# A change to a kernel

A Trainium2 kernel in raw Bass. Each change is traced through the code before it is run; then its result is given, and at the end why.

## The inputs

From the reference program:

~~~python
kernel_name = 'mk_decoder_preln_d1_seqx_r8_6f096d'
~~~

The reference program's inputs, by name, type and shape:

~~~text
x: float32 [4, 256, 256]
ctx_1024: float32 [4, 256, 128]
L0_attn_attn_norm_w: float32 [256]
L0_attn_ffn_norm_w: float32 [256]
L0_attn_qkv_w: float32 [768, 256]
L0_attn_o_w: float32 [256, 256]
L0_attn_ffn_up_w: float32 [1024, 256]
L0_attn_ffn_down_w: float32 [256, 512]
L0_xattn_Wq: float32 [128, 128]
L0_xattn_bq: float32 [128]
L0_xattn_Wk: float32 [128, 128]
L0_xattn_bk: float32 [128]
L0_ffn_w_gate: float32 [1024, 256]
L0_ffn_w_up: float32 [1024, 256]
L0_ffn_w_down: float32 [256, 1024]
~~~

## The kernel

This version passes the check below. Parts that the changes do not touch are left out, as marked.

~~~python
from contextlib import ExitStack
import numpy as np
import concourse.bass as bass
from concourse import mybir
F32 = mybir.dt.float32
BF16 = mybir.dt.bfloat16
I16 = mybir.dt.int16
ALU = mybir.AluOpType
ACT = mybir.ActivationFunctionType
AX = mybir.AxisListType
P = 128
B, S, H = 4, 256, 256
CTX = 128
TOK = B * S
TILES = TOK // P
# ... lines 16 to 21 stand in the diff
FC = FF // P
EPS = 1e-5
QMIN = 1e-5
QMAX = 127.0
ROUND = 1.5 * 2.0**23
WORD = 0x4000
ROUND_WORD = ROUND + WORD
MASKED = -1e30
TERNARY = [("qkv", HC, 3 * H), ("o", HC, H), ("down", IC, H), ("gate", HC, FF), ("up", HC, FF), ("down2", FC, H)]
STAGE_SLOTS = 2
STAGE_COLS = 2048
R = 2
VR = 3
STAGES = {
# ... lines 36 to 41 left out
    "project_qkv": ("pe", 0.65, ["z_turned"], []),
    "rope": ("dve", 1.33, ["project_qkv"], [("rope_add", R)]),
    "v_out": ("act", 0.35, ["project_qkv"], [("v_write", R)]),
    "rope_add": ("pool", 1.38, ["rope"], [("turn_qk", R)]),
    "v_write": ("sp", 0.8, ["v_out"], []),
# ... lines 47 to 60 stand in the diff
    "turn_c": ("pe", 0.1, ["quant_c"], []),
    "c_turned": ("act", 0.25, ["turn_c"], [("project_o", R)]),
    "project_o": ("pe", 0.22, ["c_turned"], []),
    "add_o": ("dve", 0.39, ["project_o", "scale_c", "centre1"], []),
    "square": ("act", 0.38, ["add_o"], []),
    "rstd2": ("pool", 1.5, ["square"], []),
    "turn_h": ("pe", 0.22, ["add_o"], []),
# ... lines 68 to 120 left out
    "store": ("sp", 0.7, ["add_out"], []),
}
FIRST_NEEDS = {"project_qkv": [("qkv_clip", 0), ("qkv_clip", 1)],
               "scale_c": [("weight_scale", 1)], "scale_a": [("weight_scale", 2)],
               "scale_f": [("weight_scale", 4)], "scale_q": [("weight_scale", 5)],
               "project_o": [("weight_out", 0)], "ffn_down": [("weight_out", 1)],
               "gate_0": [("weight_out", 3)], "ffn_down2": [("weight_out", 4)], "ffn_gate": [("fold", 0)],
               "weigh1": [("loaded", "first")], "turn_z": [("loaded", "first")], "rope": [("loaded", "rope")],
               "scores": [("loaded", "mask"), ("mask_k", 0)], "spread_v": [("clear", 0)], "rotate": [("loaded", "had")],
               "half_paired": [("weight_out", 4)]}
WARM_UP = 14
# ... lines 132 to 138 stand in the diff
               "turn_u_0": ["u_copied"], "turn_u_1": ["u_paired"],
               "hadamard_0": ["half_copied"], "hadamard_1": ["half_paired"], "ffn_down2": ["add_out"],
               "weight_sum": ["weight_scale"], "context_qk": ["context_bias", "context_bias"],
               "energy": ["energy_sum"]}
LAST_EMPTIES = {readers[k]: (name, k) for name, readers in EMPTIED_BY.items() for k in range(len(readers))
                if readers[k] not in ("context", "gated", "add_down", "weight_scale", "context_bias",
                                      "energy_sum")}
GROUPS = [(0, 1), (1, 4), (4, TILES)]
def group_of(t):
    return next(i for i, (first, after_last) in enumerate(GROUPS) if t < after_last)
TILE_LAG = 5.25
WEIGHT_RANK = [33.5, 59, -1, 32, -2.5, 161.5]
CONTEXT_RANK = -8
URGENT = {"stats1": 78, "weigh1": 24.5, "centre1": -214, "quant_z": -6, "turn_z": -71.5, "z_turned": -39,
          "project_qkv": 161, "rope": -2.5, "rope_add": 2, "v_write": 5.5, "spread_v": 199, "qk_turned": -19,
          "mask_k": 7.5, "scores": 123, "shift": 9.5, "exp": -18, "turn_p": 124.5, "p_turned": 106.5,
          "apply_p": -27, "context": -76.5, "quant_c": 26.5, "turn_c": -214, "c_turned": 2,
          "project_o": 40.5, "add_o": 6, "square": -11, "rstd2": -39.5, "turn_h": -5, "h_turned": -22,
# ... lines 157 to 166 left out
FOLD_RANK = 0.5
TABLE_LOAD = 1.3
TABLE_RANK = 620.0
def table_of(name):
    return "exp" if name in ("exp", "energy_exp") else "silu" if name.startswith("silu") else None
# ... lines 172 to 178 stand in the diff
    for k, (name, (engine, cost, needs, readers)) in enumerate(STAGES.items()):
        if name in EMPTIED_BY:
            last = set(EMPTIED_BY[name])
            readers = readers + [x for s in last.union(*(STAGES[l][2] for l in last)) - {name}
                                 if name in STAGES[s][2] or s in last for x in STAGES[s][3]]
        for t in range(TILES) if name != "mask_k" else (0,):
# ... lines 185 to 187 left out
    for t in range(TILES):
        i = group_of(t)
        nodes["stats1", t][2].append(("loaded", f"tokens{i}"))
        nodes["centre1", t][2].append(("rstd1", i))
        nodes["quant_z", t][2].append(("scale1", i))
        nodes["rope", t][2].append(("scale_z", i))
        nodes["v_out", t][2].append(("scale_z", i))
        nodes["mix", t][2].extend(("att_turned", 2 * (t // 2) + i) for i in range(2))
    for i, (first, after_last) in enumerate(GROUPS):
        n, rank = after_last - first, TILE_LAG * first
        nodes["norm1", i] = ("pool", 0.6 + 0.15 * n, [("stats1", t) for t in range(first, after_last)],
                             rank + URGENT.get("norm1", 0))
        nodes["rstd1", i] = ("pool", 1.1 + 0.2 * n, [("norm1", i)], rank + URGENT.get("rstd1", 0))
        nodes["scale1", i] = ("dve", 0.75, [("norm1", i)] + [("weigh1", t) for t in range(first, after_last)],
                              rank + URGENT.get("scale1", 0))
        nodes["scale_z", i] = ("pool", 0.26, [("scale1", i), ("weight_scale", 0)],
                               rank + URGENT.get("scale_z", 0))
    nodes["spread_k", 0] = ("sp", 0.01, [("qk_turned", 0)], nodes["spread_k", 0][3])
# ... lines 206 to 212 stand in the diff
    for c in range(HC):
        nodes["qkv_round", c] = ("dve", 0.45, [("weight_scale", 0)], WEIGHT_RANK[0])
        nodes["qkv_out", c] = ("act", 0.70, [("qkv_round", c)], WEIGHT_RANK[0])
        nodes["qkv_clip", c] = ("dve", 0.30, [("qkv_out", c)], WEIGHT_RANK[0])
    for i, (_, c, m) in enumerate(TERNARY):
        rank, n = WEIGHT_RANK[i], c * m / 1000
        if i < STAGE_SLOTS:
            free = [("loaded", f"weight{2 * i}")]
        else:
            j = i - STAGE_SLOTS
            free = [("weight_load", j)]
            nodes["weight_load", j] = ("sp", 0.7, [("weight_out", j - 1)] if j else [("qkv_out", 1)], rank)
        nodes["weight_abs", i] = ("act", 0.22 + (0.83 * n if i else 0.65), free, rank)
# ... lines 226 to 244 stand in the diff
    nodes = graph()
    order = {e: [] for e in ("pe", "act", "dve", "pool", "sp")}
    held = [(None, 0)] * BANKS
    taken = {}
    free_at = dict.fromkeys(order, 0.0) | FREE_AT
    end = {("loaded", what): time for what, time in LOADED.items()}
# ... lines 251 to 253 left out
    while any(waiting.values()):
        for e in order:
# ... lines 256 to 258 left out
            for node in waiting[e].items():
                _, _, after, rank = nodes[node]
# ... lines 261 to 263 left out
                if node[0] in EMPTIED_BY:
                    empty = [p for p in held if not p[0] or end.get(p[0], 1e9) <= now]
                    if len(empty) < len(EMPTIED_BY[node[0]]):
                        continue
                if table_of(node[0]) not in (None, table):
                    rank += TABLE_RANK
                if best is None or (rank, node) < best:
                    best = (rank, node)
            if best:
# ... lines 273 to 282 left out
                for n, reader in enumerate(EMPTIED_BY.get(node[0], [])):
# ... lines 284 to 289 left out
ORDER, TAKEN, PLANNED = plan()
def build(nc, x_in, qkv_w, o_w, down_w, gate_w, upper_w, down2_w, first_in, context_in, rope_in, mask_in, up_in,
          had_in, v_scratch, x_out):
    with ExitStack() as stack:
        def sb(name, shape, dt=F32):
# ... lines 295 to 308 stand in the diff
        had, had256 = had_tables[:, 0:P], had_tables[:, P:].rearrange("p (c m) -> p c m", c=HC)
        ones = sb("ones", [P, P])
        staging = sb("staging", [P, STAGE_SLOTS, STAGE_COLS])
        ternary = [sb(f"w_{n}", [P, c * m], BF16) for n, c, m in TERNARY]
# ... lines 313 to 318 left out
        att = sb("att", [P, 2, S])
        attT = sb("attT", [P, B, HC, S])
# ... lines 321 to 324 left out
        zT = sb("zT", [P, TILES, HC, P], BF16)
        rc = sb("rc", [P, R, 2 * H])
        rs = sb("rs", [P, R, 2 * H])
        rot = sb("rot", [P, R, 2 * H])
# ... lines 329 to 335 stand in the diff
        cT = sb("cT", [P, R, HC, P], BF16)
        junk = sb("junk", [P, H], BF16)
        junk4 = sb("junk4", [P, H], BF16)
        hT = sb("hT", [P, R, HC, P])
        ga = sb("ga", [P, R, INTER])
        aT = sb("aT", [P, R, IC, P], BF16)
        xT = sb("xT", [P, R, HC, P])
        x4T = sb("x4T", [P, R, HC, P])
        fq = sb("fq", [P, R, H])
        fT = sb("fT", [P, R, HC, P], BF16)
# ... lines 346 to 354 left out
        heads = sb("heads", [P, R, 2, NH])
        banks = stack.enter_context(nc.psum_tensor("banks", [P, BANKS, 512], F32))
# ... lines 357 to 364 left out
        dve_step, act_step, pool_step = sem("dve_step"), sem("act_step"), sem("pool_step")
        names = [n for n in STAGES if STAGES[n][0] != "sp" and n not in LAST_EMPTIES]
        names += ["norm1", "rstd1", "scale1", "scale_z", "turn_att"]
        done = {n: sem("done_" + n) for n in names}
# ... lines 369 to 374 left out
        v_spread = [sem(f"v_spread{i}") for i in range(VR)]
        k_spread = [sem(f"k_spread{i}") for i in range(R)]
        stored = sem("stored")
        qkv_part = TERNARY[0][2]
# ... lines 379 to 387 stand in the diff
        def ended(stage, t):
            if stage not in LAST_EMPTIES:
                return done[stage], t + 1
            name, k = LAST_EMPTIES[stage]
# ... lines 392 to 395 left out
        def _(sp):
            def load(dst, src, s):
                sp.dma_start(dst, src).then_inc(s, 16)
            def load_weight(i, src):
                _, c, m = TERNARY[i]
                if i == STAGE_SLOTS:
                    sp.wait_ge(qkv_integer, HC)
                elif i > STAGE_SLOTS:
                    sp.wait_ge(weight_integer, i - STAGE_SLOTS)
                load(staging[:, i % STAGE_SLOTS, 0:c * m].rearrange("p (c m) -> p c m", c=c),
                     src.rearrange("(c p) m -> p c m", p=P), weight_loaded[i])
            def load_tokens(first, last):
                load(xs[:, first:last, :], x_in[first * P:last * P, :].rearrange("(t p) m -> p t m", p=P),
                     x_loaded[GROUPS.index((first, last))])
            load_tokens(*GROUPS[0])
            load(first[:, :], first_in, first_loaded)
            load_tokens(*GROUPS[1])
            load(rope_tables[:, :], rope_in, rope_loaded)
# ... lines 414 to 416 left out
            load(mask[:, :], mask_in, mask_loaded)
            load(up_tables[:, :], up_in, up_loaded)
            load(had_tables[:, :], had_in, had_loaded)
            def v_write(t):
                sp.wait_ge(*ended("v_out", t))
                if t == 0:
                    sp.wait_ge(vs_set, 1)
                sp.dma_start(v_scratch[t * P:(t + 1) * P, :],
                             vs[:, t % R].rearrange("p h g d -> p (h g d)")).then_inc(v_written[t % R], 16)
            def spread_v(t):
                sp.wait_ge(v_written[t % R], 16 * (t // R + 1))
                if t < VR:
                    sp.wait_ge(cleared[(0, 1, 3)[t]], 1)
                if t >= VR:
                    sp.wait_ge(done["apply_p"], t - VR + 1)
                w = NH // 4 * (HD + 1)
                for h4 in range(4):
                    sp.dma_start(vd[BT * h4:BT * (h4 + 1), t % VR, :, h4, :],
                                 v_scratch[t * P:(t + 1) * P, w * h4:w * (h4 + 1)].rearrange(
                                     "(j k) m -> k j m", j=JB)).then_inc(v_spread[t % VR], 16)
            def spread_k(t):
                if t == 0:
                    return
                sp.wait_ge(*ended("qk_turned", t))
                if t == 1:
# ... lines 442 to 450 stand in the diff
            sources = [qkv_w, o_w, down_w, gate_w, upper_w, down2_w]
            run = {"v_write": v_write, "spread_v": spread_v, "spread_k": spread_k, "store": store,
                   "weight_load": lambda i: load_weight(i + STAGE_SLOTS, sources[i + STAGE_SLOTS])}
            for name, t in ORDER["sp"]:
                run[name](t)
            sp.wait_ge(stored, 16 * TILES)
        @block.gpsimd
        def _(pool):
            steps = [0]
            def step(ins):
                steps[0] += 1
                ins.then_inc(pool_step, 1)
                pool.wait_ge(pool_step, steps[0])
            g = nc.gpsimd
            g.memset(ones[:, :], 1.0).then_inc(consts_set, 1)
            g.memset(vs[:, :, :, :, HD:HD + 1], 1.0).then_inc(vs_set, 1)
            g.memset(sc[:, :, 40:41], -0.5).then_inc(consts_set, 1)
            pool.wait_ge(consts_set, 2)
            def clear(i):
                out = kd[:, 1] if i == 2 else vd[:, (0, 1, None, 2)[i]]
                g.memset(out, 0.0).then_inc(cleared[i], 1)
            def norm1(i):
                first, after_last = GROUPS[i]
                pool.wait_ge(done["stats1"], after_last)
                half, both, tmp = (sc[:, first:after_last, k] for k in (40, 3, 42))
                step(g.tensor_scalar(tmp, mv[:, first:after_last, 0, 1], 1.0 + EPS, EPS * EPS, ALU.mult, ALU.add))
                g.tensor_tensor(both, tmp, half, ALU.pow).then_inc(done["norm1"], 1)
            def rstd1(i):
                first, after_last = GROUPS[i]
                half, rstd, shift, tmp = (sc[:, first:after_last, k] for k in (40, 0, 12, 43))
                step(g.tensor_scalar(tmp, mv[:, first:after_last, 0, 1], EPS, 1.0, ALU.add, ALU.mult))
                step(g.tensor_tensor(rstd, tmp, half, ALU.pow))
                step(g.tensor_tensor(shift, mv[:, first:after_last, 0, 0], rstd, ALU.mult))
                g.tensor_scalar(shift, shift, -1.0, 1.0, ALU.mult, ALU.mult).then_inc(done["rstd1"], 1)
            def scale_z(i):
                first, after_last = GROUPS[i]
# ... lines 487 to 489 left out
                g.tensor_scalar(sc[:, first:after_last, 6], sc[:, first:after_last, 20], wscale[:, 0:1], 1.0 / QMAX,
                                ALU.mult, ALU.mult).then_inc(done["scale_z"], 1)
            def weight_round(i):
# ... lines 493 to 498 left out
            def energy_norm(i):
                free, before = free_of("energy", i)
                pool.wait_ge(free, before + 1)
                g.tensor_scalar(att[:, i % 2, :], att[:, i % 2, :], attm[:, 2, i:i + 1], -1.0 / S,
                                ALU.mult, ALU.add).then_inc(attention_ready, 1)
            def fold(_):
                pool.wait_ge(up_loaded, 16)
                for c in range(HC):
                    last = g.tensor_scalar(upw[:, c, :], upw[:, c, :], norm2w[:, c:c + 1], 1.0, ALU.mult, ALU.mult)
                    last.then_inc(up_ready, 1)
# ... lines 509 to 512 left out
            def quant_z(t):
                pool.wait_ge(done["scale1"], group_of(t) + 1)
                g.tensor_scalar(z[:, t, :], z[:, t, :], sc[:, t, 21:22], ROUND_WORD, ALU.mult,
# ... lines 516 to 520 left out
            def dequant(t, at, out, w, stage, unit=1.0):
# ... lines 522 to 524 left out
                return g.tensor_scalar(sc[:, t, out:out + 1], sc[:, t, at:at + 1], wscale[:, w:w + 1], unit,
                                       ALU.mult, ALU.mult)
            def scale_c(t):
                dequant(t, 22, 7, 1, "context").then_inc(done["scale_c"], 1)
# ... lines 529 to 535 left out
            def butterfly(t):
# ... lines 537 to 540 left out
                pairs = ha[:, t % R, :].rearrange("p (g two w) -> p two g w", two=2, w=P)
                out = hb[:, t % R, :].rearrange("p (g two w) -> p two g w", two=2, w=P)
                g.tensor_tensor(out[:, 0], pairs[:, 0], pairs[:, 1], ALU.add).then_inc(done["butterfly"], 1)
                g.tensor_tensor(out[:, 1], pairs[:, 0], pairs[:, 1], ALU.subtract).then_inc(done["butterfly"], 1)
            def rope_add(t):
# ... lines 546 to 554 stand in the diff
                pool.wait_ge(done["square"], t + 1)
                step(g.tensor_scalar(sc[:, t, 41:42], sc[:, t, 5:6], 1.0 / H, EPS, ALU.mult, ALU.add))
                g.tensor_tensor(sc[:, t, 4:5], sc[:, t, 41:42], sc[:, t, 40:41], ALU.pow)
                g.tensor_tensor(xs[:, t, :], xs[:, t, :], xhat[:, t, :], ALU.add).then_inc(done["rstd2"], 1)
            def rstd3(t):
                pool.wait_ge(done["add_down"], t + 1)
                step(g.tensor_scalar(sc[:, t, 41:42], mv[:, t, 1, 1:2], EPS, 1.0, ALU.add, ALU.mult))
                g.tensor_tensor(sc[:, t, 1:2], sc[:, t, 41:42], sc[:, t, 40:41], ALU.pow).then_inc(done["rstd3"], 1)
            def rstd4(t):
                pool.wait_ge(done["square4"], t + 1)
                step(g.tensor_scalar(sc[:, t, 41:42], sc[:, t, 14:15], 1.0 / H, EPS, ALU.mult, ALU.add))
                g.tensor_tensor(sc[:, t, 2:3], sc[:, t, 41:42], sc[:, t, 40:41], ALU.pow).then_inc(done["rstd4"], 1)
            run = {"weight_round": weight_round, "scale_z": scale_z, "scale_c": scale_c,
                   "scale_a": scale_a, "scale_f": scale_f, "scale_q": scale_q, "fold": fold, "energy_norm": energy_norm, "quant_z": quant_z,
# ... lines 569 to 574 left out
        def _(act):
            steps = [0]
            def step(ins):
                steps[0] += 1
                ins.then_inc(act_step, 1)
                act.wait_ge(act_step, steps[0])
# ... lines 581 to 600 left out
            def context_bias(i):
                act.wait_ge(context_product, i + 1)
                for k in range(2):
                    a.activation(qkx[:, i, k * 512:(k + 1) * 512], place("context_qk", i, k), ACT.Identity,
                                 bias=bqk[:, i:i + 1]).then_inc(free_of("context_qk", i, k)[0], 1)
            def energy_exp(i):
                act.wait_ge(energy_largest, i + 1)
                if i >= 2:
                    act.wait_ge(done["turn_att"], i - 1)
# ... lines 610 to 627 left out
            def v_out(t):
                act.wait_ge(done["project_qkv"], t + 1)
# ... lines 630 to 632 left out
                a.activation(vs[:, t % R, :, :, 0:HD],
                             place("project_qkv", t, 1)[:, 0:H].rearrange("p (h g d) -> p h g d", h=4, d=HD), ACT.Copy,
                             scale=sc[:, t, 6:7]).then_inc(free_of("project_qkv", t, 1)[0], 1)
            def qk_turned(t):
                if t > R:
                    act.wait_ge(k_spread[t % R], k_count(t - R))
                turned("qk", t, qkT[:, t % R], "scores")
            def exp(t):
                act.wait_ge(*ended("shift", t))
                p = pr[:, t % R]
                a.activation(p, p, ACT.Exp, scale=HD ** -0.5).then_inc(done["exp"], 1)
            def p_turned(t):
# ... lines 645 to 647 left out
            def square(t):
                act.wait_ge(*ended("add_o", t))
# ... lines 650 to 671 left out
            def quant_c(t):
                quantise(t, 22, ctx[:, t % R, :], "context").then_inc(done["quant_c"], 1)
# ... lines 674 to 692 left out
            def silu2(t, n):
# ... lines 694 to 697 left out
                a.activation(gu[:, t % R, 512 * n:512 * (n + 1)], place(f"gate_{n}", t), ACT.Silu,
                             scale=sc[:, t, 10:11]).then_inc(free_of(f"gate_{n}", t)[0], 1)
            def copied(made, t, out, before):
# ... lines 701 to 703 left out
                a.copy(out, place(made, t)).then_inc(free_of(made, t)[0], 1)
# ... lines 705 to 710 left out
            run = {"weight_abs": weight_abs, "weight_out": weight_out, "qkv_out": qkv_out,
                   "context_bias": context_bias, "energy_exp": energy_exp,
                   "att_turned": att_turned, "z_turned": z_turned, "v_out": v_out, "qk_turned": qk_turned,
                   "exp": exp, "p_turned": p_turned, "c_turned": c_turned, "square": square, "square4": square4,
# ... lines 715 to 717 left out
                   "silu2_0": lambda t: silu2(t, 0), "silu2_1": lambda t: silu2(t, 1),
                   "u_copied": u_copied, "half_copied": half_copied, "q_turned_0": lambda t: q_turned(t, 0),
                   "q_turned_1": lambda t: q_turned(t, 1)}
            for name, t in ORDER["act"]:
                run[name](t)
# ... lines 723 to 728 stand in the diff
                    pe.wait_ge(free, before)
                return place(name, t, k)
            def turn_tile(name, t, src, chunks, after):
                pe.wait_ge(*ended(after, t))
                out = claim(name, t)
                for c in range(chunks):
                    last = nc.tensor.transpose(out[:, c * P:(c + 1) * P], src[:, c * P:(c + 1) * P], ident)
                last.then_inc(done[name], 1)
            def turn_integers(name, t, src, chunks, after):
                pe.wait_ge(*ended(after, t))
                out = claim(name, t).bitcast(BF16)
                words = src.bitcast(BF16).rearrange("p (m two) -> p two m", two=2)[:, 0]
                for c in range(chunks):
                    last = nc.tensor.transpose(out[:, c * P:(c + 1) * P], words[:, c * P:(c + 1) * P], identb)
                last.then_inc(done[name], 1)
            def product(out, left, right, chunks):
                for c in range(chunks):
                    last = m(out, left[:, c, :], right[:, c, :], start=(c == 0), stop=(c == chunks - 1))
                return last
            def weight_sum(i):
                pe.wait_ge(weight_added, i + 1)
                out = claim("weight_sum", i)
# ... lines 751 to 754 left out
            def context_qk(i):
                pe.wait_ge(context_loaded, 16)
                for n in range(2):
                    last = m(claim("context_qk", i, n), wqkT[:, i * CTX:(i + 1) * CTX],
                             ctxT[:, n * 512:(n + 1) * 512], start=True, stop=True)
                last.then_inc(context_product, 1)
            def energy(i):
                b = i // 2
                if i == 0:
                    for j, k in ((0, 0), (0, 1), (1, 0), (1, 1)):
                        free, before = free_of("context_qk", j, k)
                        pe.wait_ge(free, before + 1)
                out = claim("energy", i)
                m(out[:, 0:S], qkx[:, 0, i * P:(i + 1) * P], qkx[:, 1, b * S:(b + 1) * S],
                  start=True, stop=True).then_inc(energy_ready, 1)
            def turn_att(i):
                pe.wait_ge(attention_ready, i + 1)
                out = claim("turn_att", i)
                for c in range(HC):
                    last = nc.tensor.transpose(out[:, c * P:(c + 1) * P], att[:, i % 2, c * P:(c + 1) * P], ident)
                last.then_inc(done["turn_att"], 1)
            def turn_z(t):
                if t == 0:
                    pe.wait_ge(first_loaded, 16)
                turn_integers("turn_z", t, z[:, t, :], HC, "quant_z")
            def project_qkv(t):
                pe.wait_ge(*ended("z_turned", t))
                if t == 0:
                    pe.wait_ge(qkv_ready, HC)
                left = zT[:, t]
                product(claim("project_qkv", t, 0), left, w_qkv[:, :, 0:2 * H], HC)
                product(claim("project_qkv", t, 1)[:, 0:H], left, w_qkv[:, :, 2 * H:3 * H],
                        HC).then_inc(done["project_qkv"], 1)
            def turn_qk(t):
                turn_tile("turn_qk", t, rot[:, t % R, :], 4, "rope_add")
# ... lines 790 to 806 stand in the diff
            def apply_p(t):
                pe.wait_ge(*ended("p_turned", t))
                pe.wait_ge(v_spread[t % VR], 64 * (t // VR + 1))
# ... lines 810 to 818 stand in the diff
                turn_integers("turn_c", t, ctx[:, t % R, :], HC, "quant_c")
            def project_o(t):
                pe.wait_ge(*ended("c_turned", t))
                if t == 0:
                    pe.wait_ge(weight_integer, 1)
                product(claim("project_o", t)[:, 0:H], cT[:, t % R], w_o, HC).then_inc(done["project_o"], 1)
            def turn_h(t):
                turn_tile("turn_h", t, xhat[:, t, :], HC, "add_o")
            def ffn_up(name, t, n):
                pe.wait_ge(*ended("h_turned", t))
                if t == 0:
                    pe.wait_ge(up_ready, HC)
                product(claim(name, t), hT[:, t % R], upw[:, :, n * INTER:(n + 1) * INTER], HC).then_inc(done[name], 1)
            def turn_a(t):
                turn_integers("turn_a", t, ga[:, t % R, :], IC, "quant_a")
            def ffn_down(t):
# ... lines 835 to 837 left out
                product(claim("ffn_down", t)[:, 0:H], aT[:, t % R], w_down, IC).then_inc(done["ffn_down"], 1)
            def turn_xln(t):
                turn_tile("turn_xln", t, xs[:, t, :], HC, "add_down")
            def mix(t):
                b = t // HC
# ... lines 843 to 845 left out
                product(claim("mix", t)[:, 0:H], xT[:, t % R], attT[:, b], HC).then_inc(done["mix"], 1)
            def turn_x3(t):
                turn_tile("turn_x3", t, xs[:, t, :], HC, "add_mix")
            def rotate(t):
# ... lines 850 to 852 left out
                product(claim("rotate", t)[:, 0:H], x4T[:, t % R], had256, HC).then_inc(done["rotate"], 1)
            def turn_f(t):
                turn_integers("turn_f", t, fq[:, t % R, :], HC, "quant_f")
            def gate_up(name, t, weights, n):
# ... lines 857 to 859 left out
                product(claim(name, t), fT[:, t % R], weights[:, :, 512 * n:512 * (n + 1)],
                        HC).then_inc(done[name], 1)
            def turn_u(t, n):
                turn_tile(f"turn_u_{n}", t, gu[:, t % R, 512 * n:512 * (n + 1)], 4, f"gated2_{n}")
            def hadamard(t, n):
                pe.wait_ge(*ended("u_paired", t))
                out = claim(f"hadamard_{n}", t)
                for c, chunk in enumerate((2 * n, 2 * n + 1, 2 * n + 4, 2 * n + 5)):
                    last = m(out[:, c * P:(c + 1) * P], uT[:, t % R, chunk, :], had, start=True, stop=True)
                last.then_inc(done[f"hadamard_{n}"], 1)
            def turn_q(t, n):
                turn_integers(f"turn_q_{n}", t, hb[:, t % R, 512 * n:512 * (n + 1)], 4, f"quant_q_{n}")
            def ffn_down2(t):
# ... lines 873 to 877 left out
                for c in range(FC):
                    by_bits = 4 * (c // 2 % 2) + 2 * (c // 4) + c % 2
                    last = m(out, qT[:, t % R, c, :], w_down2[:, by_bits, :], start=(c == 0), stop=(c == FC - 1))
                last.then_inc(done["ffn_down2"], 1)
# ... lines 882 to 900 left out
        def _(dve):
            steps = [0]
            v = nc.vector
            def step(ins):
                steps[0] += 1
                ins.then_inc(dve_step, 1)
                dve.wait_ge(dve_step, steps[0])
            def empties(name, t, ins, k=0):
                ins.then_inc(free_of(name, t, k)[0], 1)
# ... lines 910 to 913 left out
            def weight_scale(i):
# ... lines 915 to 924 left out
            def qkv_round(c):
                raw = qkv_chunk(staging[:, 0], c)
                v.tensor_scalar(raw, raw, winv[:, 0:1], ROUND, ALU.mult, ALU.add).then_inc(qkv_rounded, 1)
# ... lines 928 to 933 left out
                v.tensor_reduce(attm[:, 0, i:i + 1], place("energy", i)[:, 0:S], AX.X, ALU.max,
                                negate=True).then_inc(energy_largest, 1)
            def energy_sum(i):
                dve.wait_ge(energy_powers, i + 1)
                read("energy", i, v.reciprocal(attm[:, 2, i:i + 1], attm[:, 1, i:i + 1]))
            def quant_scale(t, at, src):
                s = sc[:, t, :]
                step(v.tensor_reduce(s[:, at:at + 1], src, AX.X, ALU.max, apply_absolute_value=True))
                step(v.tensor_scalar(s[:, at:at + 1], s[:, at:at + 1], QMIN, 1.0 / QMAX, ALU.max, ALU.mult))
                return v.reciprocal(s[:, at + 1:at + 2], s[:, at:at + 1])
            def factored_quant_scale(t, at, src, norm, factor):
                s = sc[:, t, :]
                step(v.tensor_reduce(s[:, at:at + 1], src, AX.X, ALU.max, apply_absolute_value=True))
                step(v.tensor_scalar(s[:, at:at + 1], s[:, at:at + 1], s[:, norm:norm + 1], QMIN, ALU.mult, ALU.max))
                step(v.reciprocal(s[:, at + 1:at + 2], s[:, at:at + 1]))
                return v.tensor_scalar(s[:, at + 1:at + 2], s[:, at + 1:at + 2], s[:, factor:factor + 1], QMAX,
                                       ALU.mult, ALU.mult)
            def stats(t, n):
                step(v.bn_stats(bn[:, t, n, :], xs[:, t, :]))
# ... lines 953 to 956 left out
            def weigh1(t):
# ... lines 958 to 960 left out
                step(v.scalar_tensor_tensor(z[:, t, :], xs[:, t, :], mv[:, t, 0, 0:1], norm1w, ALU.subtract, ALU.mult))
                v.tensor_reduce(sc[:, t, 20:21], z[:, t, :], AX.X, ALU.max,
                                apply_absolute_value=True).then_inc(done["weigh1"], 1)
            def scale1(i):
                first, after_last = GROUPS[i]
                dve.wait_ge(done["norm1"], i + 1)
                dve.wait_ge(done["weigh1"], after_last)
                both, largest, inverse = (sc[:, first:after_last, k] for k in (3, 20, 21))
                step(v.tensor_tensor(largest, largest, both, ALU.mult))
                step(v.tensor_scalar(largest, largest, QMIN, None, ALU.max))
# ... lines 971 to 977 stand in the diff
                    dve.wait_ge(rope_loaded, 16)
# ... lines 979 to 1003 stand in the diff
                    dve.wait_ge(done["turn_c"], t - R + 1)
                c = ctx[:, t % R, :]
                sums = place("apply_p", t)[:, 0:NH * (HD + 1)].rearrange("p (h d) -> p h d", d=HD + 1)
                step(v.reciprocal(heads[:, t % R, 1, :].unsqueeze(2), sums[:, :, HD:HD + 1]))
                read("apply_p", t, v.tensor_tensor(
                    c.rearrange("p (h d) -> p h d", d=HD), sums[:, :, 0:HD],
                    heads[:, t % R, 1, :].unsqueeze(2).broadcast_to([P, NH, HD]), ALU.mult))
                quant_scale(t, 22, c).then_inc(done["context"], 1)
            def add_o(t):
                dve.wait_ge(done["project_o"], t + 1)
                dve.wait_ge(done["scale_c"], t + 1)
                empties("project_o", t, v.scalar_tensor_tensor(
                    xhat[:, t, :], place("project_o", t)[:, 0:H], sc[:, t, 7:8], xhat[:, t, :], ALU.mult, ALU.add))
            def gated(t):
# ... lines 1018 to 1020 left out
                read("ffn_value", t, v.scalar_tensor_tensor(a, place("ffn_value", t), sc[:, t, 4:5], a, ALU.mult,
                                                            ALU.mult))
                quant_scale(t, 24, a).then_inc(done["gated"], 1)
            def add_down(t):
                dve.wait_ge(done["ffn_down"], t + 1)
                dve.wait_ge(done["scale_a"], t + 1)
                read("ffn_down", t, v.scalar_tensor_tensor(
                    xs[:, t, :], place("ffn_down", t)[:, 0:H], sc[:, t, 8:9], xs[:, t, :], ALU.mult, ALU.add))
                stats(t, 1).then_inc(done["add_down"], 1)
            def add_mix(t):
                dve.wait_ge(done["mix"], t + 1)
                dve.wait_ge(done["rstd3"], t + 1)
                empties("mix", t, v.scalar_tensor_tensor(xs[:, t, :], place("mix", t)[:, 0:H], sc[:, t, 1:2],
                                                         xs[:, t, :], ALU.mult, ALU.add))
            def largest_f(t):
                dve.wait_ge(done["rotate"], t + 1)
                dve.wait_ge(done["rstd4"], t + 1)
                factored_quant_scale(t, 26, place("rotate", t)[:, 0:H], 2, 2).then_inc(done["largest_f"], 1)
# ... lines 1039 to 1048 left out
            def u_paired(t):
# ... lines 1050 to 1052 left out
                out = uT[:, t % R].rearrange("p (two c) m -> p two (c m)", two=2)
# ... lines 1054 to 1064 left out
            def add_out(t):
                dve.wait_ge(done["ffn_down2"], t + 1)
                dve.wait_ge(done["scale_q"], t + 1)
                empties("ffn_down2", t, v.scalar_tensor_tensor(
                    xs[:, t, :], place("ffn_down2", t)[:, 0:H], sc[:, t, 9:10], xs[:, t, :], ALU.mult, ALU.add))
            run = {"weight_scale": weight_scale, "qkv_abs": qkv_abs,
                   "qkv_round": qkv_round, "qkv_clip": qkv_clip, "weigh1": weigh1, "scale1": scale1,
                   "energy_max": energy_max, "energy_sum": energy_sum, "stats1": stats1,
                   "rope": rope, "mask_k": mask_k, "shift": shift, "context": context, "add_o": add_o,
                   "gated": gated, "add_down": add_down, "add_mix": add_mix, "largest_f": largest_f,
                   "gated2_0": lambda t: gated2(t, 0), "gated2_1": lambda t: gated2(t, 1),
                   "u_paired": u_paired, "half_paired": half_paired, "largest_q": largest_q, "add_out": add_out}
            for name, t in ORDER["dve"]:
                run[name](t)
# ... lines 1079 to 1094 stand in the diff
        had = np.block([[had, had], [had, -had]])
        sizes[had.shape[0]] = had
    centred = sizes[H] * (np.arange(H) > 0)
    eye = np.eye(P)
    bf16 = mybir.dt.np(BF16)
    rows = lambda w: np.tile(w[None, :], (P, 1))
    together = lambda *a: np.concatenate([w.reshape(P, -1) for w in a], axis=1)
    chunks = lambda w: w.reshape(w.shape[0] // P, P, -1).swapaxes(0, 1)
    f32 = lambda w: w.astype(np.float32)
    return [
# ... lines 1105 to 1111 stand in the diff
        ("up", together(L0_attn_ffn_norm_w.reshape(HC, P).T, chunks(L0_attn_ffn_up_w.T))),
        ("had", together(f32(sizes[P] / np.sqrt(FF)), chunks(f32(centred / np.sqrt(H))))),
    ]
def kernel(**inputs):
    import concourse.bacc as bacc
# ... lines 1117 to 1119 left out
    for name, a in layouts(**{k: np.asarray(v) for k, v in inputs.items()}):
        a = np.ascontiguousarray(a)
# ... lines 1122 to 1124 left out
    scratch = nc.dram_tensor("v_scratch", (TOK, NH * (HD + 1)), F32).ap()
    build(nc, *args, scratch, out)
    result = run_bass_kernel_spmd(nc, [arrays], core_ids=[0])
    return result.results[0]["out"].reshape(B, S, H)
~~~

## The check

Each version is built for the chip and then run in the instruction-level simulator with its race detector on. The run must end, and the outputs must be finite and agree with the reference within bounds. A version can fail by a data race, a semaphore race, a deadlock, NaN or inf, wrong values, a read of memory that it has not written, or a refusal by the build. The simulator fills memory that was never written with NaN and refuses most reads of bytes that still belong to an earlier tile. The race detector takes semaphore waits and drains, with what follows from them, as order. Queue order serves between TensorE's matmuls and transposes, except in the row-tile case below; on another engine it does not order a compute instruction's write after an earlier compute instruction's read, whatever the distance. It also counts as data races, when nothing orders them, two engines on one PSUM bank and 32-partition quadrant, reads included; two matmuls from different row tiles of one tiling mode into one bank and quadrant; and two Pool instructions in which different Q7 cores both read or both write the same 16 partitions, the cores being counted from each operand's start partition. A wait on an engine's compute instruction covers its earlier compute instructions. Most reads of SBUF or PSUM bytes last written under another tensor's name are refused, padding included.

## Change 1, to the kernel above

~~~diff
--- before.py
+++ after.py
@@ -16,6 +16,8 @@
 HC = H // P
 NH, HD, BT = 16, 16, 32
 JB = P // BT
+HALF = P // 2
+ROPE = 4 * HD // 2
 INTER = 512
 IC = INTER // P
 FF = 1024
@@ -47,14 +49,14 @@
     "spread_v": ("sp", 2.4, ["v_write"], [("apply_p", VR)]),
     "turn_qk": ("pe", 0.44, ["rope_add"], []),
     "qk_turned": ("act", 0.46, ["turn_qk"], [("scores", R), ("spread_k", R)]),
-    "mask_k": ("dve", 1.7, ["qk_turned"], []),
-    "spread_k": ("sp", 5.3, ["qk_turned"], [("scores", R)]),
-    "scores": ("pe", 1.15, ["spread_k"], []),
+    "mask_k": ("dve", 1.55, ["qk_turned"], []),
+    "spread_k": ("sp", 2.65, ["qk_turned"], [("scores", R)]),
+    "scores": ("pe", 0.7, ["spread_k"], []),
     "shift": ("dve", 1.33, ["scores"], [("turn_p", R)]),
     "exp": ("act", 0.5, ["shift"], []),
     "turn_p": ("pe", 0.44, ["exp"], []),
     "p_turned": ("act", 0.46, ["turn_p"], [("apply_p", R)]),
-    "apply_p": ("pe", 0.66, ["p_turned", "spread_v"], []),
+    "apply_p": ("pe", 0.55, ["p_turned", "spread_v"], []),
     "context": ("dve", 1.47, ["apply_p"], [("turn_c", R)]),
     "quant_c": ("act", 0.37, ["context"], []),
     "scale_c": ("pool", 0.24, ["context"], []),
@@ -132,7 +134,7 @@
 BANKS = 8
 EMPTIED_BY = {"turn_" + n: [n + "_turned"] for n in ("att", "z", "qk", "p", "c", "h", "a", "xln", "x3", "f")}
 EMPTIED_BY |= {f"turn_q_{i}": [f"q_turned_{i}"] for i in range(2)}
-EMPTIED_BY |= {"project_qkv": ["rope", "v_out"], "scores": ["shift"], "apply_p": ["context"], "project_o": ["add_o"],
+EMPTIED_BY |= {"project_qkv": ["rope", "v_out"], "scores": ["shift", "shift"], "apply_p": ["context"], "project_o": ["add_o"],
                "ffn_gate": ["silu"], "ffn_value": ["gated"], "ffn_down": ["add_down"], "mix": ["add_mix"],
                "rotate": ["quant_f"],
                "gate_0": ["silu2_0"], "gate_1": ["silu2_1"], "up_0": ["gated2_0"], "up_1": ["gated2_1"],
@@ -172,7 +174,7 @@
 LATENCY = {"sp": 2.2, "act": 0.17, "pe": 0.24, "dve": 0.13, "pool": 0.12, "weight_load": 6.3}
 CLEAR_RANK = [2, -7.5, -9.5, 0]
 FREE_AT = {"pool": 1.0, "dve": 1.5, "pe": 5.5, "act": 3.0}
-LOADED = {"tokens0": 3.0, "weight0": 4.2, "weight1": 5.2, "first": 5.0, "tokens1": 6.5, "rope": 7.5, "context": 8.8,
+LOADED = {"tokens0": 3.0, "weight0": 4.2, "weight1": 5.2, "first": 5.4, "tokens1": 6.5, "rope": 7.5, "context": 8.8,
           "tokens2": 10.3, "weight2": 11.2, "mask": 11.5, "up": 14.3, "had": 15.2}
 def graph():
     nodes = {}
@@ -206,7 +208,7 @@
     nodes["spread_k", 1][2].append(("clear", 2))
     nodes["spread_v", 1][2].append(("clear", 1))
     nodes["spread_v", 2][2].append(("clear", 3))
-    for i, spent in enumerate((0.95, 0.95, 1.77, 0.95)):
+    for i, spent in enumerate((0.95, 0.95, 0.95, 0.95)):
         nodes["clear", i] = ("pool", spent, [], CLEAR_RANK[i])
     nodes["fold", 0] = ("pool", 2.25, [("loaded", "up")], FOLD_RANK)
     nodes["qkv_abs", 0] = ("dve", 0.85, [("loaded", "weight1")], WEIGHT_RANK[0])
@@ -226,19 +228,19 @@
         nodes["weight_sum", i] = ("pe", 0.3, [("weight_abs", i)] + ([] if i else [("qkv_abs", 0)]), rank)
         nodes["weight_scale", i] = ("dve", 0.33, [("weight_sum", i)], rank)
         if i:
-            nodes["weight_round", i - 1] = ("pool", 0.2 + 1.82 * n, [("weight_scale", i)], rank)
+            nodes["weight_round", i - 1] = ("pool", 0.4 + 1.82 * n, [("weight_scale", i)], rank)
             nodes["weight_out", i - 1] = ("act", 0.06 + 0.84 * n, [("weight_round", i - 1)], rank)
     for i in range(2):
-        nodes["context_qk", i] = ("pe", 1.75, [("loaded", "context")], CONTEXT_RANK)
+        nodes["context_qk", i] = ("pe", 2.5, [("loaded", "context")], CONTEXT_RANK)
         nodes["context_bias", i] = ("act", 1.1, [("context_qk", i)], CONTEXT_RANK)
     for i in range(2 * B):
         rank = CONTEXT_RANK + 2 + 2 * i
-        nodes["energy", i] = ("pe", 0.43, [("context_bias", 1)] + ([("turn_att", i - 2)] if i >= 2 else []), rank)
+        nodes["energy", i] = ("pe", 0.5, [("context_bias", 1)] + ([("turn_att", i - 2)] if i >= 2 else []), rank)
         nodes["energy_max", i] = ("dve", 0.34, [("energy", i)], rank)
         nodes["energy_exp", i] = ("act", 0.45, [("energy_max", i)] + ([("turn_att", i - 2)] if i >= 2 else []), rank)
-        nodes["energy_sum", i] = ("dve", 0.08, [("energy_exp", i)], rank)
+        nodes["energy_sum", i] = ("dve", 0.12, [("energy_exp", i)], rank)
         nodes["energy_norm", i] = ("pool", 0.44, [("energy_sum", i)], rank)
-        nodes["turn_att", i] = ("pe", 0.22, [("energy_norm", i)], rank)
+        nodes["turn_att", i] = ("pe", 0.3, [("energy_norm", i)], rank)
         nodes["att_turned", i] = ("act", 0.30, [("turn_att", i)], rank)
     return nodes
 def plan():
@@ -295,14 +297,14 @@
             return stack.enter_context(nc.sbuf_tensor(name, shape, dt))
         def sem(name):
             return stack.enter_context(nc.semaphore(name))
-        first = sb("first", [P, H + P + P // 2 + 8])
+        first = sb("first", [P, H + P + P // 2 + NH // 4])
         norm1w, ident, own_head = first[:, 0:H], first[:, H:H + P], first[:, H + P + P // 2:]
         identb = first[:, H + P:H + P + P // 2].bitcast(BF16)
         context_tables = sb("context_tables", [P, 2 + 2 * CTX + TOK])
         bqk, wqkT, ctxT = context_tables[:, 0:2], context_tables[:, 2:2 + 2 * CTX], context_tables[:, 2 + 2 * CTX:]
-        rope_tables = sb("rope_tables", [P, 2 * S // P * (HD // 2)])
-        cos, sin = (rope_tables[:, :].rearrange("p (n t d) -> p n t d", n=2, d=HD // 2)[:, n] for n in range(2))
-        mask = sb("mask", [P, NH * BT], BF16)
+        rope_tables = sb("rope_tables", [P, 2 * S // P * ROPE])
+        cos, sin = (rope_tables[:, :].rearrange("p (n t d) -> p n t d", n=2, d=ROPE)[:, n] for n in range(2))
+        mask = sb("mask", [P, NH // 2 * BT], BF16)
         up_tables = sb("up_tables", [P, HC + HC * 2 * INTER])
         norm2w, upw = up_tables[:, 0:HC], up_tables[:, HC:].rearrange("p (c m) -> p c m", c=HC)
         had_tables = sb("had_tables", [P, P + HC * H])
@@ -329,7 +331,7 @@
         vs = sb("vs", [P, R, 4, NH // 4, HD + 1])
         vd = sb("vd", [P, VR, JB, 4, NH // 4 * (HD + 1)])
         qkT = sb("qkT", [P, R, 4, P])
-        kd = sb("kd", [P, R, HC, 8, P])
+        kd = sb("kd", [P, R, HC, NH // 4, P])
         pr = sb("pr", [P, R, NH, BT])
         pT = sb("pT", [P, R, 4, P])
         ctx = sb("ctx", [P, R, H])
@@ -379,9 +381,12 @@
         def qkv_chunk(buffer, c):
             return buffer[:, c * qkv_part:(c + 1) * qkv_part]
         def k_count(t):
-            return 128 * (t // R + (1 if t % R else 0))
+            return 16 * NH // 4 * (t // R + (1 if t % R else 0))
         def place(name, t, k=0):
             return banks[:, TAKEN[name, t, k][0], :]
+        def both_scores(t):
+            low, high = sorted(TAKEN["scores", t, k][0] for k in range(2))
+            return banks[:, low:high + 1:high - low, 0:2 * P]
         def free_of(name, t, k=0):
             i, before = TAKEN[name, t, k]
             return bank_free[i], before
@@ -442,9 +447,9 @@
                     sp.wait_ge(cleared[2], 1)
                 if t >= R:
                     sp.wait_ge(done["scores"], t - R + 1)
-                for h in range(8):
-                    sp.dma_start(kd[HD * h:HD * (h + 1), t % R, :, h, :],
-                                 qkT[HD * h:HD * (h + 1), t % R, 2:4, :]).then_inc(k_spread[t % R], 16)
+                for h in range(NH // 4):
+                    sp.dma_start(kd[h::NH // 4, t % R, :, h, :],
+                                 qkT[h::NH // 4, t % R, 2:4, :]).then_inc(k_spread[t % R], 16)
             def store(t):
                 sp.wait_ge(*ended("add_out", t))
                 sp.dma_start(x_out[t * P:(t + 1) * P, :], xs[:, t, :]).then_inc(stored, 16)
@@ -546,9 +551,9 @@
                 pool.wait_ge(*ended("rope", t))
                 if t >= R:
                     pool.wait_ge(done["turn_qk"], t - R + 1)
-                half = rot[:, t % R, :].rearrange("p (g two d) -> p two g d", two=2, d=HD // 2)
-                c = rc[:, t % R, :].rearrange("p (two g d) -> p two g d", two=2, d=HD // 2)
-                s = rs[:, t % R, :].rearrange("p (two g d) -> p two g d", two=2, d=HD // 2)
+                half = rot[:, t % R, :].rearrange("p (g two d) -> p two g d", two=2, d=ROPE)
+                c = rc[:, t % R, :].rearrange("p (two g d) -> p two g d", two=2, d=ROPE)
+                s = rs[:, t % R, :].rearrange("p (two g d) -> p two g d", two=2, d=ROPE)
                 g.tensor_tensor(half[:, 0], c[:, 0], s[:, 1], ALU.subtract)
                 g.tensor_tensor(half[:, 1], c[:, 1], s[:, 0], ALU.add).then_inc(done["rope_add"], 1)
             def rstd2(t):
@@ -723,6 +728,8 @@
         @block.tensor
         def _(pe):
             m = nc.tensor.matmul
+            def half_scores(t, r):
+                return both_scores(t)[:, r, :]
             def claim(name, t, k=0):
                 free, before = free_of(name, t, k)
                 if before:
@@ -790,17 +797,23 @@
             def scores(t):
                 pe.wait_ge(*ended("qk_turned", t))
                 if t == 0:
-                    pe.wait_ge(done["mask_k"], 8)
+                    pe.wait_ge(done["mask_k"], NH // 4)
                     pe.wait_ge(mask_loaded, 16)
                 else:
                     pe.wait_ge(k_spread[t % R], k_count(t))
-                out = claim("scores", t)
-                m(out, identb, mask[:, :], start=True, stop=False, skip_group_check=True)
+                claim("scores", t, 0)
+                claim("scores", t, 1)
+                parts = [(r, j) for j in range(JB) for r in range(2)]
+                for r, j in parts:
+                    m(half_scores(t, r)[BT * j:BT * (j + 1), :], identb[HALF * r:HALF * (r + 1), HALF * r:HALF * r + BT],
+                      mask[HALF * r:HALF * (r + 1), :], start=True, stop=False, skip_group_check=True,
+                      tile_position=(HALF * r, BT * j))
                 for c in range(HC):
-                    for j in range(JB):
-                        last = m(out[BT * j:BT * (j + 1), c * 256:(c + 1) * 256], qkT[:, t % R, c, BT * j:BT * (j + 1)],
-                                 kd[:, t % R, c, :, BT * j:BT * (j + 1)], start=False, stop=(c == HC - 1),
-                                 skip_group_check=True, tile_position=(0, BT * j))
+                    for r, j in parts:
+                        last = m(half_scores(t, r)[BT * j:BT * (j + 1), c * P:(c + 1) * P],
+                                 qkT[HALF * r:HALF * (r + 1), t % R, c, BT * j:BT * (j + 1)],
+                                 kd[HALF * r:HALF * (r + 1), t % R, c, :, BT * j:BT * (j + 1)], start=False,
+                                 stop=(c == HC - 1), skip_group_check=True, tile_position=(HALF * r, BT * j))
                 last.then_inc(done["scores"], 1)
             def turn_p(t):
                 turn_tile("turn_p", t, pr[:, t % R].rearrange("p h k -> p (h k)"), 4, "exp")
@@ -810,9 +823,10 @@
                 out = claim("apply_p", t)
                 W = HD + 1
                 for g in range(4):
+                    by_half = 2 * (g % 2) + g // 2
                     for j in range(JB):
                         last = m(out[BT * j:BT * (j + 1), 4 * W * g:4 * W * (g + 1)],
-                                 pT[:, t % R, g, BT * j:BT * (j + 1)], vd[:, t % VR, j, :, W * g:W * (g + 1)],
+                                 pT[:, t % R, by_half, BT * j:BT * (j + 1)], vd[:, t % VR, j, :, W * g:W * (g + 1)],
                                  start=True, stop=True, tile_position=(0, BT * j))
                 last.then_inc(done["apply_p"], 1)
             def turn_c(t):
@@ -971,7 +985,7 @@
                 step(v.reciprocal(inverse, largest))
                 v.scalar_tensor_tensor(inverse, inverse, QMAX, both, ALU.mult, ALU.mult).then_inc(done["scale1"], 1)
             def rope(t):
-                qk = place("project_qkv", t, 0).rearrange("p (g d) -> p g d", d=HD // 2)
+                qk = place("project_qkv", t, 0).rearrange("p (g d) -> p g d", d=ROPE)
                 dve.wait_ge(done["project_qkv"], t + 1)
                 dve.wait_ge(done["scale_z"], group_of(t) + 1)
                 if t == 0:
@@ -979,25 +993,27 @@
                 if t >= R:
                     dve.wait_ge(done["rope_add"], t - R + 1)
                 def times(out, table):
-                    return v.scalar_tensor_tensor(out[:, t % R, :].rearrange("p (g d) -> p g d", d=HD // 2), qk,
+                    return v.scalar_tensor_tensor(out[:, t % R, :].rearrange("p (g d) -> p g d", d=ROPE), qk,
                                                   sc[:, t, 6:7], table[:, t % 2, :].unsqueeze(1).broadcast_to(
-                                                      [P, 4 * NH, HD // 2]), ALU.mult, ALU.mult)
+                                                      [P, NH, ROPE]), ALU.mult, ALU.mult)
                 times(rc, cos)
                 empties("project_qkv", t, times(rs, sin))
             def mask_k(_):
                 dve.wait_ge(*ended("qk_turned", 0))
-                for h in range(8):
+                for h in range(NH // 4):
                     v.tensor_scalar(kd[:, 0, :, h, :], qkT[:, 0, 2:4, :], own_head[:, h:h + 1], None,
                                     ALU.mult).then_inc(done["mask_k"], 1)
             def shift(t):
                 dve.wait_ge(done["scores"], t + 1)
                 if t >= R:
                     dve.wait_ge(done["turn_p"], t - R + 1)
-                s = place("scores", t).rearrange("p (h k) -> p h k", k=BT)
-                step(v.tensor_reduce(heads[:, t % R, 0, :], s, AX.X, ALU.max))
-                empties("scores", t, v.tensor_tensor(pr[:, t % R], s,
-                                                       heads[:, t % R, 0, :].unsqueeze(2).broadcast_to([P, NH, BT]),
-                                                       ALU.subtract))
+                s = both_scores(t).rearrange("p r (h k) -> p r h k", k=BT)
+                largest = heads[:, t % R, 0, :].rearrange("p (r h) -> p r h", r=2)
+                step(v.tensor_reduce(largest, s, AX.X, ALU.max))
+                last = v.tensor_tensor(pr[:, t % R].rearrange("p (r h) k -> p r h k", r=2), s,
+                                       largest.unsqueeze(3).broadcast_to([P, 2, NH // 2, BT]), ALU.subtract)
+                empties("scores", t, last, 0)
+                empties("scores", t, last, 1)
             def context(t):
                 dve.wait_ge(done["apply_p"], t + 1)
                 if t >= R:
@@ -1079,16 +1095,17 @@
 def layouts(x, ctx_1024, L0_attn_attn_norm_w, L0_attn_ffn_norm_w, L0_attn_qkv_w, L0_attn_o_w, L0_attn_ffn_up_w,
             L0_attn_ffn_down_w, L0_xattn_Wq, L0_xattn_bq, L0_xattn_Wk, L0_xattn_bk, L0_ffn_w_gate, L0_ffn_w_up,
             L0_ffn_w_down):
-    qk = L0_attn_qkv_w[:2 * H].reshape(2, NH, 2, HD // 2, H).transpose(2, 0, 1, 3, 4).reshape(2 * H, H)
+    qk = L0_attn_qkv_w[:2 * H].reshape(2, NH // 4, 4, 2, HD // 2, H).transpose(3, 0, 1, 4, 2, 5).reshape(2 * H, H)
     val = L0_attn_qkv_w[2 * H:].reshape(NH // 4, 4, HD, H).transpose(1, 0, 2, 3).reshape(H, H)
     qkv = np.concatenate([qk, val]).T
     inv_freq = (1.0 / np.float32(10000.0) ** (np.arange(0, HD, 2, dtype=np.float32) / np.float32(HD))).astype(np.float32)
     angle = np.outer(np.arange(S, dtype=np.float32), inv_freq).astype(np.float32).astype(np.float64)
     by_tile = lambda a: a.reshape((S // P, P) + a.shape[1:]).swapaxes(0, 1).astype(np.float32)
-    cos = by_tile(np.cos(angle))
-    sin = by_tile(np.sin(angle))
+    four_heads = lambda a: np.repeat(a, 4, axis=1)
+    cos = by_tile(four_heads(np.cos(angle)))
+    sin = by_tile(four_heads(np.sin(angle)))
     later = np.arange(BT)[None, :] > (np.arange(P) % BT)[:, None]
-    mask = np.tile(np.where(later, MASKED, 0.0), (1, NH))
+    mask = np.tile(np.where(later, MASKED, 0.0), (1, NH // 2))
     had = np.ones((1, 1))
     sizes = {}
     while had.shape[0] < 256:
@@ -1105,7 +1122,7 @@
         ("x", x.reshape(TOK, H)), ("qkv_w", qkv), ("o_w", L0_attn_o_w.T), ("down_w", L0_attn_ffn_down_w.T),
         ("gate_w", L0_ffn_w_gate.T), ("upper_w", L0_ffn_w_up.T), ("down2_w", L0_ffn_w_down.T),
         ("first", together(rows(L0_attn_attn_norm_w), f32(eye), eye.astype(bf16).view(np.float32),
-                           f32(np.repeat(np.eye(8), HD, axis=0)))),
+                           f32(np.tile(np.eye(NH // 4), (2 * HD, 1))))),
         ("context", together(L0_xattn_bq, L0_xattn_bk, L0_xattn_Wq.T, L0_xattn_Wk.T,
                              ctx_1024.reshape(TOK, CTX).T)),
         ("rope", together(cos, sin)), ("mask", mask.astype(bf16)),
~~~

### Trace

1. Hunks in order.
- Constants: `HALF`=64, `ROPE`=32.
- `STAGES` costs change. `EMPTIED_BY["scores"]` becomes two entries, both `"shift"`. `LOADED` and graph costs change.
- `first` loses 4 columns. `rope_tables` becomes [128,128], `mask` [128,256] and `kd` [P,2,2,4,128].
- `k_count` changes its unit, and `both_scores` is new.
- `spread_k` issues 4 DMAs on partitions `h::4`. `rope_add` regroups by 32.
- `scores` uses two row tiles and two banks. `apply_p` reads `pT` through `by_half`.
- `rope`, `mask_k` and `shift` get new shapes, and `shift` frees two banks.
- `layouts` changes the qk order, cos and sin, the mask and the head selector.

2. Weight order. `reshape(2, 4, 4, 2, 8, H).transpose(3, 0, 1, 4, 2, 5)` gives columns (two, qk, a, d, b), with head = 4a+b. Viewed by 32, g runs over (two, qk, a), 16 groups, and the inner index is 4d+b. `np.repeat(a, 4, axis=1)` puts angle d at 4d..4d+3, which matches. The broadcast [P,16,32] has 512 elements, the size of the projection bank.

3. `rope_add`. `c` and `s` split (two g d) with g=8, and `half` splits (g two d) with g=8. So `rot` holds (qk, a, two, d, b), 64 columns per a. A 128-column chunk c of q carries a=2c on partitions 0-63 and a=2c+1 on 64-127, and b is p%4. The `rot` width is 8·2·32=512. The two Pool writes cover disjoint columns, as their two halves.

4. Does `kd` isolate heads? `own_head` is `np.tile(np.eye(4), (32,1))`, so column h selects p%4==h. `mask_k` multiplies both chunks for h=0..3 and fills all of `kd[:, 0]`. For slot 1, `clear(2)` zeroes `kd[:, 1]`, and `spread_k` at t=1 waits for `cleared[2]`. Each DMA then writes 32 partitions h, h+4, ..., the same set. The step of 4 partitions is in dim 0, and the later dims stay inside the row. That matches the Trainium skill's DMA page, which takes partitions from dim 0 alone. At t=2 slot 0 is reused: off-head rows still hold the zeros from `mask_k`. Layout is consistent.

5. Counts. `k_count` is `16 * NH // 4`=64 per spread tile. t=1 gives 64; t=2 gives 64, since tile 0 had no DMA; t=3 gives 128; t=7 gives 64·4=256. Four DMAs of 16 give the same. `scores` at t=0 waits for `done["mask_k"]` at 4, and four increments occur. `qk_turned` at t=3 waits for `k_count(1)`=64. At t=2 slot 0 of `qkT` was read by `mask_k`, which precedes `scores(0)` through that wait; `turned` names "scores" but its body is left out.

6. `scores` mask products. K=64, M=32, N=256. The stationary `identb[64r:64r+64, 64r:64r+32]` is an identity in its first 32 rows and zero below. Output row i is mask row 64r+i, with i in 0..31. The mask depends on p%32 and is one pattern for 8 heads, so each quadrant j gets the right rows. `start=True` clears bank r in quadrant j and sets the bits of columns 0-255.

7. Key products. For chunk c and half r the output columns c·128..+127 hold (b, key), 4·32=128. Both q and k come from partitions 64r..64r+63, so head a=2c+r. All carry `start=False` onto set bits and accumulate on the mask. K=64 starts at 0 or 64, and the output starts at 32j, agreeing with `tile_position=(HALF * r, BT * j)`.

8. Can different row tiles meet in one bank? r=0 always takes `low` and r=1 `high`; `both_scores` slices `low:high+1:high-low`, exactly two banks if they differ. The planner asks for `len(empty)` of at least `len(EMPTIED_BY[...])`, here 2, as for `project_qkv`; the choosing lines are left out. Equal banks would give a zero slice step and break at once. With distinct banks the row tiles never share one within a call. Both `claim` calls precede the first matmul, so sorting the banks against k does no harm.

9. Completion. `last` is the r=1, j=3, c=1 matmul, the final one issued. The Trainium skill's TensorE page says matmuls start and end in program order, including concurrent tiles, so `done["scores"]` covers the other bank too.

10. `shift`. `s` is [128,2,8,32] with one fp32 PSUM source; its reduction lands in [128,2,8] of `heads`. The step wait orders that write before the subtraction. `largest` broadcasts to [P,2,8,32], in SBUF, so only one tensor input is in PSUM. Three free dims fit the operands, and the Trainium skill's advanced page allows one instruction to read several banks. `pr` is a full 16×32 write with the same turn_p wait.

11. Releases. `empties("scores", t, last, 0)` and `(…, 1)` put two increments on one instruction, with different semaphores because the banks differ. Could the builder refuse two updates? No printed line elsewhere does this, and the Trainium skill does not say that it is forbidden. The risk remains but is not a demonstrated fault. If accepted, both fire after the last read of both banks. `LAST_EMPTIES["shift"]` becomes ("scores", 1), and `exp` waits on that bank at before+1, reached by the same instruction. Each bank gets one increment per claim, as `before` expects.

12. `apply_p`. `pr` order is (r, c, b), so transposed chunk index 2r+c holds a=2c+r. For g=a, r=g%2 and c=g//2, hence `2 * (g % 2) + g // 2`. g=0,1,2,3 take chunks 0,2,1,3, holding a=0,1,2,3. `pT` partitions are 32b+key and `vd` rows 32·h4+key with h4=b, so the pairs match. Output order is unchanged for `context` and `w_o`.

13. Space and first writes. `kd` falls by 8 KiB per partition and `mask` by 512 bytes; `rope_tables` grows by 384. All table columns are loaded whole. Bank demand rises by one per live `scores`; the planner runs at build time, and its full course cannot be followed from the printed lines.

14. Forecast: layouts, counts and bank separation agree, so a pass is expected. The riskiest new access is the two-row-tile write into two banks, closed by `both_scores(t)[:, r, :]`. The chief remaining doubt is the doubled increment in `shift`, which would show as a build refusal.

Verdict before the run: it passes the check (chance of passing: 77 in 100).

### Result

The version was refused by the build.

~~~text
AssertionError: I-2950: 2 semaphore updates (bank_free5, bank_free6) on one instruction; bass accepts 1. The compiler would reject bank_free6. Put bank_free6 on a later instruction.
  line 914, in build: @block.vector
  line 1094, in _: run[name](t)
  line 1016, in shift: empties("scores", t, last, 1)
  line 923, in empties: ins.then_inc(free_of(name, t, k)[0], 1)
~~~

## Trying a fix

Step 11 raised this doubt and the message settles it: `shift` calls `empties` twice on `last`, so `bank_free5` and `bank_free6` both land on one instruction, which accepts 1. Each bank needs its own instruction, and the `k` = 1 release must come last, because `exp` waits on that bank only.

~~~diff
--- before.py
+++ after.py
@@ -1011,8 +1011,9 @@
                 largest = heads[:, t % R, 0, :].rearrange("p (r h) -> p r h", r=2)
                 step(v.tensor_reduce(largest, s, AX.X, ALU.max))
-                last = v.tensor_tensor(pr[:, t % R].rearrange("p (r h) k -> p r h k", r=2), s,
-                                       largest.unsqueeze(3).broadcast_to([P, 2, NH // 2, BT]), ALU.subtract)
-                empties("scores", t, last, 0)
-                empties("scores", t, last, 1)
+                for k in range(2):
+                    r = int(TAKEN["scores", t, k][0] > TAKEN["scores", t, 1 - k][0])
+                    empties("scores", t, v.tensor_tensor(
+                        pr[:, t % R, NH // 2 * r:NH // 2 * (r + 1), :], s[:, r],
+                        largest[:, r].unsqueeze(2).broadcast_to([P, NH // 2, BT]), ALU.subtract), k)
             def context(t):
                 dve.wait_ge(done["apply_p"], t + 1)
~~~

Each subtraction now reads one bank and carries one increment. `r` follows the bank order that `both_scores` uses, so whichever bank `k` names is the one read and freed. The reduction over both banks has ended by the step wait. The `k` = 1 subtraction is issued last, so the wait of `exp` covers the other half. Counts stay at one per claim. A later fault hidden by the refusal, in the row tiles for instance, is the main risk. Chance of passing: 83 in 100.

The patched version passed the check.

The run confirms that one release per subtraction is accepted, and that the row tiles and layouts hold in the check; the patched version was not run on a chip. The patch cures the fault for the check. It gives up the single subtraction over both banks, while the reduction over both stays. The planned cost of `shift`, 1.33, was left as it was. The printed code shows no other place to mend. That `exp` waits on the `k` = 1 bank rests in part on lines of `ended` that are left out.

## Why change 1 failed

The rule that decides the case comes from the message: this builder accepts one semaphore update on a compute instruction such as this subtraction. Before the change `EMPTIED_BY["scores"]` held one reader, so the subtraction in `shift` freed one bank and carried one increment.

On a chip. The build refuses this version, so no program exists and nothing reaches a chip.

The trace in hindsight. Step 11 found the place and asked the right question, "Could the builder refuse two updates?", but for want of a printed rule against it held the risk not to be a demonstrated fault. The printed code gave a hint, though no proof: `project_qkv` also has two entries, yet its banks are freed by separate instructions, `times(rs, sin)` in `rope` and the `a.activation` in `v_out`. `context_bias` likewise releases one bank per activation, and `butterfly` increments `done["butterfly"]` once on each of two instructions.

Step 14 named the doubled increment as the chief remaining doubt, yet called the two-row-tile write the riskiest access and forecast a pass at 77. The patched version passed with that write unchanged. The recounted figures of steps 5 and 13 stand: `k_count` 64, 64, 128 and 256, and `kd` down by 8 KiB. Step 8's distinct banks hold for the refused call too.

To carry over. When a change makes one instruction the last reader of two PSUM banks with separate free semaphores, count the `then_inc` calls on that instruction. By this builder's message it may carry only one.
